# A change to a kernel

A Trainium2 kernel in raw Bass. Each change is traced through the code before it is run; then its result is given, and at the end why.

## The inputs

The reference program's inputs, by name, type and shape:

~~~text
x: float32 [2, 1024, 256]
ctx_1024: float32 [2, 154, 256]
fside_Bx16xSxS2_0: float32 [2, 16, 1024, 154]
mask_Bx16xSxS2_bk1: bool [2, 16, 1024, 154]
L0_attn_W_to: float32 [128, 256]
L0_attn_log_decay: float32 [64]
L0_attn_frequencies: float32 [64]
L0_attn_W_from: float32 [256, 128]
L0_attn_ln1_g: float32 [256]
L0_attn_ln1_b: float32 [256]
L0_attn_ln3_g: float32 [256]
L0_attn_ln3_b: float32 [256]
L0_attn_W_ffn1: float32 [1024, 256]
L0_attn_b_ffn1: float32 [1024]
L0_attn_W_ffn2: float32 [256, 1024]
L0_attn_b_ffn2: float32 [256]
L0_xattn_Wq: float32 [256, 256]
L0_xattn_bq: float32 [256]
L0_xattn_Wk: float32 [256, 256]
L0_xattn_bk: float32 [256]
L0_xattn_Wv: float32 [256, 256]
L0_xattn_bv: float32 [256]
L0_xattn_Wo: float32 [256, 256]
L0_xattn_bo: float32 [256]
L0_ffn_w1: float32 [1024, 256]
L0_ffn_conv_w: float32 [1024, 1, 3]
L0_ffn_conv_b: float32 [1024]
L0_ffn_w2: float32 [256, 1024]
L1_attn_Q: float32 [64, 256, 16]
L1_attn_K: float32 [64, 256, 16]
L1_attn_V: float32 [64, 256, 16]
L1_attn_W: float32 [256, 64, 16]
L1_xattn_q_weights: float32 [256, 16, 64]
L1_xattn_k_weights: float32 [256, 16, 64]
L1_xattn_v_weights: float32 [256, 16, 64]
L1_xattn_g_weights: float32 [256, 16, 64]
L1_xattn_g_bias: float32 [16, 64]
L1_xattn_o_weights: float32 [16, 64, 256]
L1_xattn_o_bias: float32 [256]
L1_ffn_w_gate: float32 [768, 256]
L1_ffn_w_up: float32 [768, 256]
L1_ffn_w_down: float32 [256, 768]
~~~

## The kernel

This version passes the check below. Parts that the changes do not touch are left out, as marked.

~~~python
from contextlib import ExitStack
import numpy as np
import concourse.bass as bass
from concourse import mybir
F32 = mybir.dt.float32
F32R = mybir.dt.float32r
BF16 = mybir.dt.bfloat16
U8 = mybir.dt.uint8
ALU = mybir.AluOpType
ACT = mybir.ActivationFunctionType
AX = mybir.AxisListType
P = 128
B, S, D = 2, 1024, 256
N = B * S
NT = N // P
BT = S // P
# ... lines 17 to 35 left out
class Stage:
    def __init__(self, prog, name, n=1, fence=True):
        self.prog, self.name, self.n, self.fence = prog, name, n, fence
        self.queue = {e: [] for e in ENGINES}
        self.signals = dict.fromkeys(ENGINES, 0)
        prog.stages.append(self)
        self.debug = {}
    def step(self, eng, fn, *waits, mark=None):
        self.queue[eng].append((waits, fn, None, mark))
        self.signals[eng] += 1
        return Token(self, eng, self.signals[eng])
    def join(self):
        for e in ENGINES:
            self.queue[e].append((dict(self.signals), None, None, "join"))
    def group(self, name):
        return Group(self.prog.sem(name), self)
    def dma(self, eng, group, fn, *waits):
        group.count += 1
        self.queue[eng].append((waits, fn, group, None))
    def pe(self, fn, *w):
        return self.step("pe", fn, *w)
    def act(self, fn, *w):
        return self.step("act", fn, *w)
    def dve(self, fn, *w, mark=None):
# ... lines 60 to 70 stand in the diff
            second[k]()
            k += 1
        if later:
            later.pop(0)()
class Program:
    def __init__(self, nc, ctx):
        self.nc, self.ctx, self.stages, self.names = nc, ctx, [], 0
        self.progress = {e: self.sem("progress_" + e) for e in ENGINES}
        self.alone = {e: self.sem("alone_" + e) for e in ENGINES}
    def sem(self, name):
        self.names += 1
        return self.ctx.enter_context(self.nc.semaphore(f"{name}_{self.names}"))
    def emit(self):
        base = dict.fromkeys(ENGINES, CREDIT)
        for s in self.stages:
# ... lines 86 to 88 left out
            s.end = dict(base)
# ... lines 90 to 93 left out
    def run(self, name, eng):
        eng.sem_inc(self.progress[name], CREDIT)
        before = None
        for s in self.stages:
            if before is not None:
                for other in ENGINES:
                    if before.end[other] > CREDIT:
                        eng.wait_ge(self.progress[other], before.end[other])
            before = s
# ... lines 103 to 109 left out
    def body(self, name, eng, s, i):
        waited = {}
        held = False
# ... lines 113 to 119 left out
        for waits, fn, group, mark in s.queue[name]:
# ... lines 121 to 129 left out
            for w in waits:
                if w is None:
                    continue
                if isinstance(w, Arrival):
                    eng.wait_ge(w.sem, 16 * w.count(i))
                    held = held or s.n > 1
                    continue
                if isinstance(w, Group):
                    here = w.stage is s
                    value = 16 * w.count * ((i + 1) if here else w.stage.n)
                    if waited.get(id(w)):
                        continue
                    waited[id(w)] = True
                    held = held or here
                    eng.wait_ge(w.sem, value)
                    continue
                here = w.stage is s
                key = (w.eng, w.lag, here)
                at = w.idx if here else w.stage.base[w.eng] + (w.stage.n - 1) * w.stage.signals[w.eng] + w.idx
                if waited.get(key, -1) >= at:
                    continue
                waited[key] = at
                if here:
                    assert w.lag <= 0 or s.base[w.eng] > s.signals[w.eng] * w.lag
                    at = s.base[w.eng] + (i - w.lag) * s.signals[w.eng] + w.idx
                    held = True
                eng.wait_ge(self.progress[w.eng], at)
                if name == "sp" and here and s.n > 1:
                    eng.sem_inc(self.alone[name], 1)
            if held and s.n > 1 and (name in ("pool", "sp") or mark == "alone"):
                eng.sem_inc(self.alone[name], 1)
            held = False
            last = fn(eng, i)
            s.debug[name] = last
            if group is None:
# ... lines 165 to 167 left out
def build(nc, a, out):
    ctx = ExitStack()
    with ctx:
        ctx.enter_context(nc.allow_non_contiguous_dma(reason="small vectors, read as columns"))
        pr = Program(nc, ctx)
# ... lines 173 to 176 left out
        def cols(t, start, n):
            return t[:, bass.ds(start, n)]
        PS = ctx.enter_context(nc.psum_tensor("PS", [P, 8, 512], F32))
        X = sb("X", [P, NT * D])
# ... lines 181 to 186 left out
        xs = sb("xs", [P, D])
        st6 = sb("st6", [P, 6])
        mv = sb("mv", [P, 2])
        rstd = sb("rstd", [P, 2])
        s0 = Stage(pr, "constants")
        g_x = s0.group("load_x")
        s0.dma("sp", g_x, lambda e, i: e.dma_start(X[:, :].rearrange("p (t d) -> p t d", d=D),
# ... lines 194 to 200 left out
        s0.dve(lambda e, i: e.tensor_copy(r[:, :], X[:, 0:D]), g_x)
        def flip(st, src, dst, waits=(), banks=(6, 7), split=4):
# ... lines 203 to 206 left out
            for n, k in enumerate(range(0, len(src), split)):
# ... lines 208 to 211 left out
                def tr(e, i, part=part, ps=ps, width=width):
# ... lines 213 to 215 left out
                t = st.pe(tr, *waits, read.get(bank))
                d = dst[n]
                cp = (lambda e, i, d=d, ps=ps, m=len(part), w=width: e.copy(d, ps[0:w, 0:m * P])) if n % 2 else \
                     (lambda e, i, d=d, ps=ps, m=len(part), w=width: e.tensor_copy(d, ps[0:w, 0:m * P]))
                read[bank] = st.act(cp, t) if n % 2 else st.dve(cp, t)
                last = (last or []) + [read[bank]]
            return last
        def stats(st, src, t):
            t = st.dve(lambda e, i: e.bn_stats(st6[:, :], src), t)
# ... lines 225 to 242 stand in the diff
            scale, turn, held = norm_steps(st, t, tile)
            scale()
            turn()
            return held["end"]
        sc = ExitStack()
        with sc:
            W1T = sb("W1T", [P, DC, 4 * D], scope=sc)
            W2T = sb("W2T", [P, 8, D], scope=sc)
# ... lines 251 to 259 left out
            with lo:
# ... lines 261 to 264 left out
                st = Stage(pr, "spectral weights")
# ... lines 266 to 288 left out
                t = st.dve(lambda e, i: e.tensor_scalar(par[:, 14:15], par[:, 13:14], float(np.pi / 2), None, ALU.add), t)
# ... lines 290 to 298 left out
            def affine_flip(st, t, tile, g, dst):
                t = stats(st, r[:, :], t)
                t = st.dve(lambda e, i: e.tensor_scalar(xs[:, :], r[:, :], mv[:, 0:1], rstd[:, 1:2], ALU.subtract, ALU.mult), t)
                def tr(e, i):
                    for c in range(DC):
                        m = e.transpose(PS[:, 7, c * P:(c + 1) * P], xs[:, c * P:(c + 1) * P], ident[:, :])
                    return m
                t = st.pe(tr, t)
                for c in range(DC):
                    st.act(lambda e, i, c=c: e.activation(dst[:, c, bass.ds(tile(i) * P, P)], PS[:, 7, c * P:(c + 1) * P], ACT.Identity,
                                                          scale=lnc[:, g + c:g + c + 1], bias=lnc[:, g + 2 + c:g + 3 + c]), t)
            st = Stage(pr, "first norm", NT)
            t = st.dve(lambda e, i: e.tensor_copy(r[:, :], cols(X, i * D, D)))
            affine_flip(st, t, lambda i: i, 0, XT)
            st = Stage(pr, "spectral input")
            for k in range(2):
# ... lines 315 to 323 left out
                ti = st.act(lambda e, i, k=k, sl=sl: e.mul(vr[:, sl], PS[:, 2 + k, :], par[:, 10:11]), t)
                tr_ = st.act(lambda e, i, k=k, sl=sl: e.mul(vi[:, sl], PS[:, k, :], par[:, 11:12]), t)
                st.dve(lambda e, i, k=k, sl=sl: e.scalar_tensor_tensor(vr[:, sl], PS[:, k, :], par[:, 9:10], vr[:, sl], ALU.mult, ALU.add), tr_)
                st.dve(lambda e, i, k=k, sl=sl: e.scalar_tensor_tensor(vi[:, sl], PS[:, 2 + k, :], par[:, 9:10], vi[:, sl], ALU.mult, ALU.add), tr_)
# ... lines 328 to 331 left out
            st = Stage(pr, "recurrence setup")
            t = st.pool(lambda e, i: e.memset(sq[:, :, :], 0.0))
            first = sq[:, 0, :].rearrange("p (t k) -> p t k", k=6)
            second = sq[:, 1, :].rearrange("p (t k) -> p t k", k=6)
            for dst, col in ((first[:, :, 0], 8), (first[:, :, 3], 8), (second[:, :, 0], 12), (second[:, :, 3], 7)):
                t = st.dve(lambda e, i, dst=dst, col=col: e.tensor_scalar(dst, dst, par[:, col:col + 1], None, ALU.add), t)
            st = Stage(pr, "recurrence", S // C)
            t = None
            for v, slot in ((vr, 2), (vi, 5)):
                t = st.dve(lambda e, i, v=v, slot=slot: e.tensor_copy(second[:, 0:C, slot], cols(v, i * C, C)))
            for k in range(C):
                d0 = bass.AP(sq, 6 * k + 5, [[2 * W, P], [-1, 6]])
                d1 = bass.AP(sq, W + 6 * k, [[2 * W, P], [1, 6]])
                t = st.dve(lambda e, i, d0=d0, d1=d1: e.tensor_tensor_scan(nx[:, :], d0, d1, 0.0, ALU.mult, ALU.add), t)
                o = bass.AP(sq, 6 * k + 7, [[2 * W, P], [W, 2], [3, 2]])
                t = st.dve(lambda e, i, o=o: e.tensor_scalar(o, bass.AP(nx, 2, [[6, P], [0, 2], [3, 2]]), 10.0, -10.0, ALU.min, ALU.max), t)
            st.dve(lambda e, i: e.tensor_copy(cols(vr, i * C, C), second[:, 1:C + 1, 1]), t, mark="alone")
            st.dve(lambda e, i: e.tensor_copy(cols(vi, i * C, C), second[:, 1:C + 1, 4]), t)
            st.dve(lambda e, i: e.tensor_copy(sq[:, :, 1:5:3], sq[:, :, 6 * C + 1:6 * C + 5:3]), t)
            zs = sb("zs", [P, P], scope=sc)
            for b in range(B):
                st = Stage(pr, "from spectrum", BT)
# ... lines 354 to 356 left out
                t = st.dve(lambda e, i, b=b: e.scalar_tensor_tensor(r[:, :], PS[:, 0, 0:D], 0.1, cols(X, (i + b * BT) * D, D), ALU.mult, ALU.add), t)
                st.pool(lambda e, i, b=b: e.tensor_tensor(cols(X, (i + b * BT) * D, D), cols(X, (i + b * BT) * D, D), r[:, :], ALU.add), t)
                affine_flip(st, t, lambda i, b=b: i + b * BT, 4, XT)
            hT = sb("hT", [P, 8, 512], scope=sc)
            b2s = sb("b2s", [P, D], scope=sc)
            st = Stage(pr, "bias")
            st.dve(lambda e, i: e.tensor_scalar(b2s[:, :], b2r[:, :], 0.1, None, ALU.mult))
            st = Stage(pr, "gelu network", N // 512)
            free, made = [None] * 3, []
            for k in range(8):
# ... lines 367 to 370 left out
                t = st.pe(mm, free[k % 3])
                free[k % 3] = st.act(lambda e, i, k=k: e.activation(hT[:, k, :], PS[:, k % 3, :], ACT.Gelu, bias=b1c[:, k:k + 1]), t)
            made = free[7 % 3]
            t = None
            for q in range(4):
# ... lines 376 to 380 left out
                tx = st.pool(lambda e, i, q=q: e.tensor_tensor(cols(X, (i * 4 + q) * D, D), cols(X, (i * 4 + q) * D, D), b2s[:, :], ALU.add), t)
                t = st.dve(lambda e, i, q=q: e.scalar_tensor_tensor(r[:, :], PS[:, 4, 0:D], 0.1, cols(X, (i * 4 + q) * D, D), ALU.mult, ALU.add), t, tx)
                t = norm(st, t, lambda i, q=q: i * 4 + q)
        KT = S2 - P
        ctxT = sb("ctxT", [P, DC, B * S2])
        with ExitStack() as lo:
            cm = sb("cm", [P, B, D], scope=lo)
            ct = sb("ct", [P, B, D], scope=lo)
            st = Stage(pr, "context")
# ... lines 390 to 403 left out
        def cross(name, dv, WQ, WK, WV, WO, load, qcol, kcol, vrow, orow, gate=None, bias=None, mask=None, qscale=1.0):
            hp = P // dv
            M = H // hp
            with ExitStack() as sc:
# ... lines 408 to 414 left out
                sS = sb(name + "S", [P, H, S2], scope=sc)
# ... lines 416 to 420 left out
                PT = sb(name + "PT", [P, 20, P], scope=sc)
                yT = sb(name + "yT", [P, M, P], scope=sc)
                if gate:
                    gT = sb(name + "gT", [P, M, P], scope=sc)
                if bias is not None:
                    bs = sb(name + "bs", [P, H, S2], scope=sc)
                    mk = sb(name + "mk", [P, H, S2], U8, scope=sc)
                st = Stage(pr, name + " setup")
                st.pool(lambda e, i: e.memset(Pt[:, :, :], 0.0))
                st.dve(lambda e, i: e.tensor_reduce(hm[:, :], ident[:, :].rearrange("p (h k) -> p h k", h=hp), AX.X, ALU.add))
                def batch(b):
                    st = Stage(pr, name + " keys")
# ... lines 433 to 435 left out
                    for m in range(M):
# ... lines 437 to 441 left out
                        if kcol is None:
# ... lines 443 to 448 left out
                    for k in range(0, E, 512):
# ... lines 450 to 461 left out
                        for j in range(hp):
                            n = nh // hp
                            dst = Vm[:, h0 + j:h0 + nh:hp, j * dv:(j + 1) * dv]
                            src = PS[:, bank, 0:w].rearrange("p (m j v) -> p m j v", j=hp, v=dv)[:, :, j, :]
                            if vrow is None:
                                st.dve(lambda e, i, dst=dst, src=src: e.tensor_copy(dst, src), t, zv)
                            else:
                                vb = vrow[:, 0:w].rearrange("p (m j v) -> p m j v", j=hp, v=dv)[:, :, j, :]
                                st.dve(lambda e, i, dst=dst, src=src, vb=vb: e.tensor_tensor(dst, src, vb, ALU.add), t, zv)
                        for h in range(h0, h0 + nh):
                            blk = h // 4 if dv == 16 else h // hp
                            j = h % 4
                            dst = Vt[32 * j:32 * j + KT, blk, (h % hp) * dv:(h % hp + 1) * dv]
                            src = PS[0:KT, bank + 1, (h - h0) * dv:(h - h0 + 1) * dv]
                            if vrow is None:
                                st.act(lambda e, i, dst=dst, src=src: e.copy(dst, src), t, zt)
                            else:
                                vb = vrow[0:KT, h * dv:(h + 1) * dv]
                                st.dve(lambda e, i, dst=dst, src=src, vb=vb: e.tensor_tensor(dst, src, vb, ALU.add), t, zt)
                    arrived = {}
                    def fetch(st, tile, group, *waits):
                        st.dma("sp", group, lambda e, i: e.dma_start(bs[:, :, :], bias[b, :, bass.ds(tile(i) * P, P), :].rearrange("h q k -> q h k")), *waits)
                        st.dma("sp", group, lambda e, i: e.dma_start(mk[:, :, :], mask[b, :, bass.ds(tile(i) * P, P), :].rearrange("h q k -> q h k")), *waits)
                    halves = range((M + 3) // 4)
                    def project(st, tile, W, dst, hf, bank, evac, *waits):
                        ms = list(range(hf * 4, min(M, hf * 4 + 4)))
                        def mm(e, i):
                            for q, m in enumerate(ms):
                                for c in range(DC):
# ... lines 491 to 503 stand in the diff
                            tq[hf] = project(st, tile, WQ, qT, hf, 0, ev, tq.get(hf - 1))
                        pieces = [(m, j, min(3, hp - j)) for m in range(M) for j in range(0, hp, 3)]
                        def scores(n, m, j, w):
                            bank = 1 + n % 3
                            h0 = m * hp + j
                            src = PS[:, bank, 0:w * S2]
                            own = sS[:, h0:h0 + w, :]
                            t = st.pe(lambda e, i: e.matmul(src, qT[:, m, :], Kbd[:, m, j * S2:(j + w) * S2], start=True, stop=True), tq[m // 4], free[n % 3])
                            if bias is not None:
                                bb = bs[:, h0:h0 + w, :].rearrange("p h k -> p (h k)")
                                t = free[n % 3] = last["bias"] = st.dve(lambda e, i: e.tensor_tensor(own.rearrange("p h k -> p (h k)"), src, bb, ALU.add), t, ready)
                                src3 = own
                            else:
                                src3 = src.rearrange("p (h k) -> p h k", h=w)
                            t = st.dve(lambda e, i: e.tensor_reduce(nm[:, h0:h0 + w], src3, AX.X, ALU.max, negate=True), t)
                            for h in range(w):
                                te = st.act(lambda e, i, h=h: e.activation(sS[:, h0 + h, :], src3[:, h, :], ACT.Exp, bias=nm[:, h0 + h:h0 + h + 1], accum_out=sm[:, h0 + h:h0 + h + 1]), t)
                            if bias is None:
# ... lines 522 to 527 stand in the diff
                            if mask is not None:
                                t = last["mask"] = st.dve(lambda e, i: e.tensor_tensor(sS[:, h0:h1, :], sS[:, h0:h1, :], mk[:, h0:h1, :], ALU.mult), t, ready)
                            rb = lambda w: bass.AP(rl, h0, [[H, P], [1, 8], [0, w]])
                            st.pool(lambda e, i: e.tensor_tensor(Pm[:, h0:h1, :], sS[:, h0:h1, 0:P], rb(P), ALU.mult), t, tr_, flipped)
                            st.pool(lambda e, i: e.tensor_tensor(Pt[:, h0:h1, 0:KT], sS[:, h0:h1, P:S2], rb(KT), ALU.mult), t, tr_, flipped)
                        steps = []
                        for n, (m, j, w) in enumerate(pieces):
                            if j == 0 and m % 4 == 0:
                                steps.append(lambda m=m: queries(m // 4))
                            steps.append(lambda n=n, m=m, j=j, w=w: scores(n, m, j, w))
                            if m * hp + j + w in (8, H):
                                steps.append(lambda h0=m * hp + j + w - 8: normalise(h0))
# ... lines 540 to 547 stand in the diff
                        def turn(n):
                            bank = 4 + n % 2
                            srcs = [Pm[:, 4 * n + q, :] if n < 4 else Pt[:, 4 * q:4 * q + 4, :].rearrange("p h k -> p (h k)") for q in range(4)]
                            def tr(e, i):
                                for q, x in enumerate(srcs):
                                    y = e.transpose(PS[:, bank, q * P:(q + 1) * P], x, ident[:, :])
                                return y
                            t = st.pe(tr, free.get(bank))
                            if n == 4:
                                carry["flipped"] = t
                            dst = PT[:, 4 * n:4 * n + 4, :].rearrange("p n q -> p (n q)")
                            if n % 2:
                                free[bank] = st.act(lambda e, i: e.copy(dst, PS[:, bank, :]), t)
                            else:
                                free[bank] = st.dve(lambda e, i: e.tensor_copy(dst, PS[:, bank, :]), t)
                            pts.append(free[bank])
                        def values(hf):
                            bank = 4 + hf
                            def pv(e, i):
                                for q, m in enumerate(range(hf * 4, min(M, hf * 4 + 4))):
                                    o = PS[:, bank, q * P:(q + 1) * P]
                                    for j in range(hp):
                                        e.matmul(o, Vm[:, m * hp + j, :], PT[:, m * hp + j, :], start=j == 0, stop=False)
                                    if dv == 16:
                                        for t4 in (2 * m, 2 * m + 1):
                                            x = e.matmul(o, Vt[:, t4, :], PT[:, 16 + t4, :], start=False, stop=t4 == 2 * m + 1)
                                    else:
                                        x = e.matmul(o, Vt[:, m, :], PT[:, 16 + m // 2, :], start=False, stop=True)
                                return x
                            t = st.pe(pv, *pts)
                            ms = slice(hf * 4, min(M, hf * 4 + 4))
                            w = (ms.stop - ms.start) * P
                            dst = yT[:, ms, :].rearrange("p m q -> p (m q)")
                            if gate:
                                ty.append(st.dve(lambda e, i: e.tensor_tensor(dst, PS[:, bank, 0:w], gT[:, ms, :].rearrange("p m q -> p (m q)"), ALU.mult), t, tg[hf]))
                            else:
                                ty.append(st.dve(lambda e, i: e.tensor_copy(dst, PS[:, bank, 0:w]), t))
                        def out_():
                            T = lambda i: tile(i) + b * BT
                            tx = st.pool(lambda e, i: e.tensor_tensor(cols(X, T(i) * D, D), cols(X, T(i) * D, D), orow[:, :], ALU.add))
                            def oproj(e, i):
                                for m in range(M):
# ... lines 590 to 601 stand in the diff
                        fetch(st, lambda i: 0, gb)
                        more = lambda st, tile: lambda *t: fetch(st, tile, gb, *t)
                        at = lambda count: Arrival(gb, count)
# ... lines 605 to 619 stand in the diff
            wT = {k: sb("x0" + k + "T", [P, DC, D], scope=sc) for k in ("Wq", "Wk", "Wv", "Wo")}
            raw = {k: sb("x0" + k, [P, DC, D], scope=sc) for k in ("Wq", "Wk", "Wv", "Wo")}
            colv = sb("x0col", [P, 6], scope=sc)
            bvr = sb("x0bv", [P, D], scope=sc)
            bor = sb("x0bo", [P, D], scope=sc)
            st = Stage(pr, "cross attention 0 weights")
            g = st.group("load_cross0")
            for k in raw:
# ... lines 628 to 636 left out
            cross("x0", 16, lambda c, m: wT["Wq"][:, c, m * P:(m + 1) * P], lambda c, m: wT["Wk"][:, c, m * P:(m + 1) * P],
                  lambda c, k, w: wT["Wv"][:, c, :], lambda m: wT["Wo"][:, m, :], None, colv[:, 4:6], colv[:, 2:4], bvr, bor, qscale=0.25)
# ... lines 639 to 641 left out
        def ternary_network(sc):
# ... lines 643 to 647 left out
            with ExitStack() as lo:
# ... lines 649 to 651 left out
                st = Stage(pr, "ternary weights")
# ... lines 653 to 659 left out
                for n in range(2):
# ... lines 661 to 664 left out
                    t = st.dve(lambda e, i, n=n: e.tensor_scalar(wj[:, :], wr[n][:, :], wsc[:, 4 + n:5 + n], MAGIC, ALU.mult, ALU.add), t)
                    t = st.dve(lambda e, i, n=n: e.tensor_scalar(wj[:, :], wj[:, :], MAGIC + 1, MAGIC - 1, ALU.min, ALU.max), t)
                    prev = t = st.dve(lambda e, i, n=n: e.tensor_scalar(wi[n][:, :], wj[:, :], MAGIC, None, ALU.subtract), t)
# ... lines 668 to 691 left out
            def first_product(b):
                st = Stage(pr, "ternary first product", BT)
                T = lambda i, b=b: i + b * BT
                t = st.dve(lambda e, i: e.tensor_reduce(am[:, :], cols(X, T(i) * D, D), AX.X, ALU.max, apply_absolute_value=True))
                ts, td = row_scale(st, t, s4, am[:, :], wsc[:, 2:3], 0, None)
                t = st.dve(lambda e, i: e.tensor_scalar(r[:, :], cols(X, T(i) * D, D), s4[:, 2:3], MAGIC, ALU.mult, ALU.add), ts)
                t = st.dve(lambda e, i: e.tensor_scalar(xi[:, :], r[:, :], MAGIC, None, ALU.subtract), t)
                def tr(e, i):
# ... lines 700 to 702 left out
                tt = st.pe(tr, t)
# ... lines 704 to 706 left out
                for hf in range(2):
                    def mm(e, i, hf=hf):
                        for q in range(4):
                            k = hf * 4 + q
                            for c in range(DC):
                                m = e.matmul(PS[:, hf, q * P:(q + 1) * P], w1i[:, c, k * P:(k + 1) * P], xiT[:, c, :], start=c == 0, stop=c == DC - 1)
                        return m
                    t = st.pe(mm, ti)
                    st.dve(lambda e, i, hf=hf, b=b: e.tensor_tensor(hb[:, hf * 4:hf * 4 + 4, b, bass.ds(1 + i * P, P)], PS[:, hf, :].rearrange("p (k q) -> p k q", q=P),
# ... lines 716 to 722 left out
            def second_product(b):
                st = Stage(pr, "convolution", S // 512)
                free = [None, None]
                for k in range(EC):
                    y = cv[:, k % 2, :]
                    t = st.act(lambda e, i, k=k, y=y, b=b: e.activation(y, hb[:, k, b, bass.ds(1 + i * 512, 512)], ACT.Identity, scale=cw[:, k, 1:2], bias=cw[:, k, 3:4]), free[k % 2])
                    t = st.dve(lambda e, i, k=k, y=y, b=b: e.scalar_tensor_tensor(y, hb[:, k, b, bass.ds(i * 512, 512)], cw[:, k, 0:1], y, ALU.mult, ALU.add), t)
                    t = st.dve(lambda e, i, k=k, y=y, b=b: e.scalar_tensor_tensor(y, hb[:, k, b, bass.ds(2 + i * 512, 512)], cw[:, k, 2:3], y, ALU.mult, ALU.add), t)
                    ts = free[k % 2] = st.act(lambda e, i, k=k, y=y: e.activation(hs[:, k, :], y, ACT.Silu), t)
                t = ts
                tprev = None
                def tile(q, t, tprev):
                    qs = slice(q * P, (q + 1) * P)
                    def tr(e, i, qs=qs):
                        for k in range(EC):
                            m = e.transpose(PS[:, k // 4, (k % 4) * P:(k % 4 + 1) * P], hs[:, k, qs], ident[:, :])
                        return m
                    t = st.pe(tr, t, tprev)
                    t = st.dve(lambda e, i: e.tensor_reduce(am[:, :], PS[:, 0:2, :], AX.XY, ALU.max, apply_absolute_value=True), t)
                    ts, td = row_scale(st, t, s5[:, q, :], am[:, :], wsc[:, 3:4], 0, None)
                    t = spread(st, ts, s5[:, q, 2:3], 5)
                    t = st.act(lambda e, i: e.copy(rsb[:, :], PS[:, 5, 0:P]), t)
                    t = st.dve(lambda e, i, qs=qs: e.tensor_tensor(hm_[:, :, :], hs[:, :, qs], bass.AP(rsb, 0, [[P, P], [0, EC], [1, P]]), ALU.mult), t)
                    t = st.dve(lambda e, i: e.tensor_scalar(hq[:, :, :], hm_[:, :, :], MAGIC, MAGIC, ALU.add, ALU.subtract), t)
                    def mm(e, i):
                        for k in range(EC):
                            m = e.matmul(PS[:, 4, 0:D], hq[:, k, :], w2i[:, k, :], start=k == 0, stop=k == EC - 1)
                        return m
                    t = st.pe(mm, t)
                    T = lambda i, b=b, q=q: i * 4 + q + b * BT
                    t = st.dve(lambda e, i, q=q, T=T: e.scalar_tensor_tensor(r[:, :], PS[:, 4, 0:D], s5[:, q, 3:4], cols(X, T(i) * D, D), ALU.mult, ALU.add), t)
                    return norm(st, t, T)
# ... lines 755 to 761 left out
        def causal_attention(sc):
            YT = sb("YT", [P, HP, S], scope=sc)
            WzT = sb("WzT", [P, HP, D], scope=sc)
            ys = sb("ys", [P, HP, P], scope=sc)
            def output(b):
                st = Stage(pr, "causal output", BT)
                T = lambda i: i + b * BT
# ... lines 769 to 774 left out
                t = st.dve(lambda e, i: e.scalar_tensor_tensor(r[:, :], PS[:, 0, 0:D], 1.0 / 16, cols(X, T(i) * D, D), ALU.mult, ALU.add), t)
                norm(st, t, T)
            with ExitStack() as inner:
                wqkv = [sb(f"w{k}T", [P, DC, H * 64], scope=inner) for k in "qkv"]
                with ExitStack() as lo:
# ... lines 780 to 782 left out
                    st = Stage(pr, "causal weights")
# ... lines 784 to 788 left out
                    def prep(k, c, hf, bank):
                        v = raw[k][:, :].rearrange("q (d h) -> q h d", h=H)
                        def tr(e, i):
                            for q in range(8):
                                m = e.transpose(PS[:, bank, q * 64:(q + 1) * 64], v[:, hf * 8 + q, c * P:(c + 1) * P], ident[0:64, 0:64])
                            return m
                        t = st.pe(tr, g, used.get(bank))
                        dst = wqkv[k][:, c, hf * 512:(hf + 1) * 512]
                        used[bank] = (st.act(lambda e, i: e.copy(dst, PS[:, bank, :]), t) if bank % 2 else
                                      st.dve(lambda e, i: e.tensor_copy(dst, PS[:, bank, :]), t))
                    for n, (k, c, hf) in enumerate((k, c, hf) for k in range(3) for c in range(DC) for hf in range(2)):
                        prep(k, c, hf, n % 4)
# ... lines 801 to 806 left out
                for s in range(2):
                    sets.append({
# ... lines 809 to 813 left out
                        "V": sb(f"V{s}", [P, BT, P], scope=inner),
                    })
                vT = sb("vT", [P, S], scope=inner)
                nmx = sb("nmx", [P, 2, BT, 2], scope=inner)
                nm16 = sb("nm16", [P, 2, BT], scope=inner)
# ... lines 819 to 823 left out
                st = Stage(pr, "causal setup")
# ... lines 825 to 832 left out
                def prepare(st, b, pair, u, carry):
                    free = {6: carry.get(6), 7: carry.get(7)}
                    read = carry.get("read" + u["name"])
                    turn = [0]
# ... lines 837 to 839 left out
                    def bank_():
                        turn[0] += 1
                        return 6 + turn[0] % 2
                    def weights():
                        for k in range(3):
                            tw.append(st.act(lambda e, i, k=k: e.copy(wp[:, k, :, :], wqkv[k][:, :, bass.ds(pair(i) * P, P)]), carry.get("projected")))
                    def project(k, blk):
# ... lines 847 to 852 left out
                        t = carry["projected"] = st.pe(mm, tw[k], free[bank])
                        if k == 2:
                            free[bank] = done["v", blk] = st.act(lambda e, i: e.copy(vT[:, sl], PS[:, bank, :]), t, carry.get("turned"))
                            return
                        for h in range(2):
                            src = PS[h * 64:h * 64 + 64, bank, :]
                            if k == 0:
                                for half in range(2):
                                    th = st.act(lambda e, i, h=h, half=half, src=src: e.copy(u["qhi"][half * 64:half * 64 + 64, h, sl], src), t, read)
                                free[bank] = done["q", blk] = st.dve(lambda e, i, h=h, src=src: e.tensor_tensor(
                                    u["q2"][0:64, h, sl], src, u["qhi"][h * 64:h * 64 + 64, h, sl].bitcast(F32), ALU.subtract), th, read)
                            else:
                                th = st.act(lambda e, i, h=h, src=src: e.copy(u["khl"][0:64, h, sl], src), t, read)
                                th = st.act(lambda e, i, h=h, src=src: e.copy(u["k2"][0:64, h, sl], src), t, read)
                                free[bank] = done["k", blk] = st.dve(lambda e, i, h=h, src=src: e.tensor_tensor(
                                    u["khl"][64:P, h, sl], src, u["khl"][0:64, h, sl].bitcast(F32), ALU.subtract), th, read)
                    def values_(hf):
                        bank = bank_()
                        def tr(e, i):
                            for q in range(4):
                                m = e.transpose(PS[:, bank, q * P:(q + 1) * P], vT[:, (hf * 4 + q) * P:(hf * 4 + q + 1) * P], ident[:, :])
                            return m
                        t = carry["turned"] = st.pe(tr, done["v", hf], free[bank])
                        free[bank] = carry["values"] = st.act(lambda e, i: e.copy(u["V"][:, hf * 4:hf * 4 + 4, :].rearrange("p j v -> p (j v)"), PS[:, bank, :]), t, read)
                    def maximum(h, qt, part):
# ... lines 878 to 885 left out
                        t = st.pe(mm, done["q", qt // 4], done["k", part], free[bank])
                        done["m", h] = free[bank] = st.dve(lambda e, i: e.tensor_reduce(nmx[:, h, qt, part:part + 1], PS[:, bank, 0:k1 - k0], AX.X, ALU.max, negate=True), t, carry.get(("nmx", h)))
                    def maxima(h):
                        bank = bank_()
                        t = carry["nmx", h] = st.dve(lambda e, i: e.tensor_reduce(nm16[:, h, :], nmx[:, h, :, :], AX.X, ALU.min), done["m", h], carry.get(("nm16", h)))
                        t = carry["nm16", h] = st.pe(lambda e, i: e.transpose(PS[0:BT, bank, 0:P], nm16[:, h, :], ident[:, :]), t, free[bank])
                        free[bank] = carry["maxima"] = st.dve(lambda e, i: e.tensor_tensor(
                            u["q2"][64:64 + BT, h, :].rearrange("p (t q) -> p t q", q=P),
                            bass.AP(PS, bank * 512, [[8 * 512, BT], [0, BT], [1, P]]), bass.AP(ident, 0, [[P, BT], [1, BT], [0, P]]), ALU.mult), t, read)
                        carry[6], carry[7] = free[6], free[7]
                    out_ = [lambda: (weights(), project(0, 0))]
                    out_ += [lambda k=k, blk=blk: project(k, blk) for k, blk in ((1, 0), (2, 0), (0, 1), (1, 1), (2, 1))]
                    out_ += [lambda hf=hf: values_(hf) for hf in range(2)]
                    for h in range(2):
                        out_ += [lambda h=h, qt=qt, part=part: maximum(h, qt, part) for qt in range(BT) for part in range(1 + (qt >= 4))]
                        out_.append(lambda h=h: maxima(h))
                    return out_
                def attend(st, b, pair, u, carry):
                    free = carry.setdefault("free", [None] * 4)
                    used = carry.setdefault("used", [[] for _ in range(6)])
                    ready = [carry.get("maxima"), carry.get("values")]
                    summed = carry.setdefault("summed", {})
                    held = {}
                    sums = {}
                    def scores(qb, j, n):
                        c0 = max(0, (j - 4 * qb) * P)
                        q0, q1 = qb * 512 + c0, (qb + 1) * 512
                        for h in range(2):
# ... lines 914 to 923 left out
                            t = st.pe(mm, free[bank], *ready)
                            t = free[bank] = held[h] = st.act(lambda e, i, bank=bank, slot=slot: e.activation(px[:, slot, o], PS[:, bank, o], ACT.Exp, scale=1.0 / 256), t, *used[slot])
                            dst, src = sp_[:, qb, h, o], px[:, slot, o]
                            used[slot] = []
                        return [held[0], held[1]]
                    def add(qb, j, n, ts):
                        c0 = max(0, (j - 4 * qb) * P)
                        for h in range(2):
                            adder = (st.pool, st.dve)[h]
                            slot, before = 2 * (n % 3) + h, 2 * ((n - 1) % 3) + h
                            dst, src, one = sp_[:, qb, h, c0:512], px[:, slot, c0:512], px[:, before, c0:512]
                            if j == 0 and qb == 0:
                                sums[h] = adder(lambda e, i, h=h, slot=slot: e.tensor_copy(sp_[:, 0, h, 0:P], px[:, slot, 0:P]), ts[h], summed.get(0))
                                used[slot].append(sums[h])
                            elif j == 1:
                                sums[h] = adder(lambda e, i, dst=dst, src=src, one=one: e.tensor_tensor(dst, one, src, ALU.add), ts[h], summed.get(qb))
# ... lines 940 to 944 left out
                    def values(qb, j, n, ts, first):
                        c0 = max(0, (j - 4 * qb) * P)
                        def mm(e, i):
                            for h in range(2):
                                m = e.matmul(PS[h * 64:(h + 1) * 64, 4, c0:512], u["V"][:, j, h * 64:(h + 1) * 64], px[:, 2 * (n % 3) + h, c0:512],
                                             start=j == 0, stop=j == 4 * qb + 3, skip_group_check=True)
                            return m
                        t = st.pe(mm, *ts, first)
                        for h in range(2):
                            used[2 * (n % 3) + h].append(t)
                        return t
                    state = {"n": carry.get("n", 0), "y": carry.get("y")}
                    waiting = []
                    def turn(qb, j):
                        ts = scores(qb, j, state["n"])
                        if waiting:
                            add(*waiting[-1])
                        waiting.append((qb, j, state["n"], ts))
                        if len(waiting) > 2:
                            values(*waiting.pop(0), state["y"])
                        state["n"] += 1
                    def close(qb):
                        add(*waiting[-1])
                        while waiting:
                            ty = values(*waiting.pop(0), state["y"])
# ... lines 970 to 974 left out
                        dst = lambda i: YT[:, bass.ds(pair(i), 1), qb * 512:(qb + 1) * 512].rearrange("p o q -> p (o q)")
# ... lines 976 to 989 left out
                    out_ = []
# ... lines 991 to 1012 left out
        def cross_attention_1(sc):
# ... lines 1014 to 1025 left out
            cross("x1", 64, lambda c, m: w["q"][:, c, m * P:(m + 1) * P], lambda c, m: w["k"][:, c, m * P:(m + 1) * P],
                  lambda c, k, n: w["v"][:, c, k:k + n], lambda m: wo[:, m, :], None, None, None, None, bor,
                  gate=(lambda c, m: w["g"][:, c, m * P:(m + 1) * P], gcol),
# ... lines 1029 to 1033 left out
        def swiglu_network(sc):
            wT = {k: sb(f"f{k}T", [P, DC, IC * P], scope=sc) for k in ("gate", "up")}
# ... lines 1036 to 1089 left out
            free = [None] * 4
# ... lines 1091 to 1172 left out
~~~

## The check

Each version is built for the chip and then run in the instruction-level simulator with its race detector on. The run must end, and the outputs must be finite and agree with the reference within bounds. A version can fail by a data race, a semaphore race, a deadlock, NaN or inf, wrong values, a read of memory that it has not written, or a refusal by the build. The simulator fills memory that was never written with NaN and refuses most reads of bytes that still belong to an earlier tile.

## Change 1, to the kernel above

~~~diff
--- before.py
+++ after.py
@@ -60,11 +60,11 @@
         return self.step("dve", fn, *w, mark=mark)
     def pool(self, fn, *w):
         return self.step("pool", fn, *w)
-def weave(first, second, spare=0, later=()):
+def weave(first, second, lead=0, spare=0, later=()):
     n, m = len(first), len(second)
     i = k = 0
     while i < n or k < m:
-        if k >= m or (i < n and i * m <= k * (n - spare)):
+        if k >= m or (i < n and (i - lead) * m <= k * (n - spare - lead)):
             first[i]()
             i += 1
         else:
@@ -225,18 +225,18 @@
             t = st.dve(lambda e, i: e.bn_aggr(mv[:, :], st6[:, :]), t, mark="alone")
             t = st.pool(lambda e, i: e.tensor_scalar(rstd[:, 0:1], mv[:, 1:2], 1e-5, None, ALU.add), t)
             return st.pool(lambda e, i: e.tensor_tensor(rstd[:, 1:2], rstd[:, 0:1], neghalf[:, :], ALU.pow), t)
-        def norm_steps(st, t, tile):
+        def norm_steps(st, t, tile, turned=lambda: None):
             held = {}
             def scale():
                 s = stats(st, r[:, :], t() if callable(t) else t)
-                held["t"] = s = st.dve(lambda e, i: e.tensor_scalar(xs[:, :], r[:, :], mv[:, 0:1], rstd[:, 1:2], ALU.subtract, ALU.mult), s)
+                held["t"] = s = st.dve(lambda e, i: e.tensor_scalar(xs[:, :], r[:, :], mv[:, 0:1], rstd[:, 1:2], ALU.subtract, ALU.mult), s, turned())
                 st.pool(lambda e, i: e.tensor_copy(cols(X, tile(i) * D, D), xs[:, :]), s)
             def turn():
                 def tr(e, i):
                     for c in range(DC):
                         m = e.transpose(PS[:, 7, c * P:(c + 1) * P], xs[:, c * P:(c + 1) * P], ident[:, :])
                     return m
-                s = st.pe(tr, held["t"])
+                s = held["turned"] = st.pe(tr, held["t"])
                 held["end"] = st.act(lambda e, i: e.copy(XT[:, :, bass.ds(tile(i) * P, P)], PS[:, 7, 0:D].rearrange("p (c q) -> p c q", c=DC)), s)
             return scale, turn, held
         def norm(st, t, tile):
@@ -491,13 +491,15 @@
                                     x = e.matmul(PS[:, bank, q * P:(q + 1) * P], W(c, m), XT[:, c, bass.ds((tile(i) + b * BT) * P, P)], start=c == 0, stop=c == DC - 1)
                             return x
                         t = st.pe(mm, *waits)
+                        if evac is None:
+                            return st.act(lambda e, i: e.mul(dst[:, ms[0]:ms[-1] + 1, :].rearrange("p m q -> p (m q)"), PS[:, bank, 0:len(ms) * P], qscale), t)
                         for q, m in enumerate(ms):
                             r_ = st.act(lambda e, i, q=q, m=m: evac(e, dst[:, m, :], PS[:, bank, q * P:(q + 1) * P], m), t)
                         return r_
                     def probabilities(st, tile, carry, ready=None, after=None):
                         tq, free, last = {}, [None] * 3, {}
                         if qcol is None:
-                            ev = lambda e, d, s, m: e.mul(d, s, qscale)
+                            ev = None
                         else:
                             ev = lambda e, d, s, m: e.activation(d, s, ACT.Identity, scale=qscale, bias=qcol[:, m:m + 1])
                         def queries(hf):
@@ -522,6 +524,8 @@
                                 free[n % 3] = te
                             last["exp"] = te
                         def normalise(h0):
+                            while carry["turns"]:
+                                carry["turns"].pop(0)()
                             h1 = h0 + 8
                             t, flipped = last["exp"], carry["flipped"]
                             tr_ = st.dve(lambda e, i: e.reciprocal(rl[:, h0:h1], sm[:, h0:h1]), t)
@@ -540,8 +544,8 @@
                         if after:
                             steps.append(lambda: after(last["bias"], last["mask"]))
                         return steps
-                    def result(st, tile, carry):
-                        free, pts, tg, ty, left = {}, [], {}, [], {}
+                    def result(st, tile, carry, before=None):
+                        free, pts, tg, ty = {}, [], {}, []
                         def gates(hf):
                             WG, gcol = gate
                             tg[hf] = project(st, tile, WG, gT, hf, 6, lambda e, d, s, m: e.activation(d, s, ACT.Sigmoid, bias=gcol[:, m:m + 1]), tg.get(hf - 1))
@@ -590,12 +594,27 @@
                                     x = e.matmul(PS[:, 7, D:2 * D], yT[:, m, :], WO(m), start=m == 0, stop=m == M - 1)
                                 return x
                             t = st.pe(oproj, *ty)
-                            left["t"] = st.dve(lambda e, i: e.tensor_tensor(r[:, :], PS[:, 7, D:2 * D], cols(X, T(i) * D, D), ALU.add), t, tx)
-                        scale, flipx, _ = norm_steps(st, lambda: left["t"], lambda i: tile(i) + b * BT)
-                        nothing = lambda: None
-                        return [lambda n=n: turn(n) for n in range(5)] + ([lambda hf=hf: gates(hf) for hf in halves] if gate else []) + \
-                            [lambda hf=hf: values(hf) for hf in halves] + \
-                            [out_, scale, nothing, nothing, flipx]
+                            carry["r"] = st.dve(lambda e, i: e.tensor_tensor(r[:, :], PS[:, 7, D:2 * D], cols(X, T(i) * D, D), ALU.add), t, tx, carry.get("scaled"))
+                        carry["turns"] = [lambda n=n: turn(n) for n in range(5)]
+                        def next_turn():
+                            if carry["turns"]:
+                                carry["turns"].pop(0)()
+                        steps = [next_turn] * 5 + ([lambda hf=hf: gates(hf) for hf in halves] if gate else []) + \
+                            [lambda hf=hf: values(hf) for hf in halves] + [out_]
+                        if before:
+                            scale, flipx = settle(st, before, carry)
+                            steps.insert(1, scale)
+                            steps.insert(5, flipx)
+                        return steps
+                    def settle(st, tile, carry):
+                        scale, flipx, held = norm_steps(st, lambda: carry.get("r"), lambda i: tile(i) + b * BT, lambda: carry.get("turned"))
+                        def first():
+                            scale()
+                            carry["scaled"] = held["t"]
+                        def second():
+                            flipx()
+                            carry["turned"] = held["turned"]
+                        return first, second
                     st = Stage(pr, name + " first tile")
                     if bias is not None:
                         gb = st.group(name + "_bias_and_mask")
@@ -605,15 +624,20 @@
                     else:
                         more = lambda st, tile: None
                         at = lambda count: None
-                    weave(probabilities(st, lambda i: 0, {"flipped": None}, at(lambda i: 2), more(st, lambda i: 1)), [])
-                    st = Stage(pr, name + " attention", BT - 2)
+                    weave(probabilities(st, lambda i: 0, {"flipped": None, "turns": []}, at(lambda i: 2), more(st, lambda i: 1)), [])
+                    st = Stage(pr, name + " second tile")
                     carry = {}
-                    weave(result(st, lambda i: i, carry), probabilities(st, lambda i: i + 1, carry, at(lambda i: 2 * i + 4), more(st, lambda i: i + 2)))
+                    weave(result(st, lambda i: 0, carry), probabilities(st, lambda i: 1, carry, at(lambda i: 4), more(st, lambda i: 2)), lead=2)
+                    st = Stage(pr, name + " attention", BT - 3)
+                    carry = {}
+                    weave(result(st, lambda i: i + 1, carry, lambda i: i), probabilities(st, lambda i: i + 2, carry, at(lambda i: 2 * i + 6), more(st, lambda i: i + 3)), lead=2, spare=2)
                     st = Stage(pr, name + " last tiles")
                     carry = {}
-                    weave(result(st, lambda i: BT - 2, carry), probabilities(st, lambda i: BT - 1, carry, at(lambda i: 2 * BT)))
+                    weave(result(st, lambda i: BT - 2, carry, lambda i: BT - 3), probabilities(st, lambda i: BT - 1, carry, at(lambda i: 2 * BT)), lead=2)
                     st = Stage(pr, name + " last tile")
-                    weave(result(st, lambda i: BT - 1, {}), [])
+                    carry = {}
+                    for step in result(st, lambda i: BT - 1, carry, lambda i: BT - 2) + list(settle(st, lambda i: BT - 1, carry)):
+                        step()
                 for b in range(B):
                     batch(b)
         def cross_attention_0(sc):
~~~

### Trace

1. The diff, in order.
   - `weave` gains `lead`, which shifts the ratio between the two lists.
   - `norm_steps` gains `turned()`, an extra wait on the DVE write of `xs`, and stores `held["turned"]`.
   - `project` with `evac is None` makes one ACT `mul` over all `ms`, reading PSUM bank `bank`; `ev = None` when `qcol is None`.
   - `normalise` first drains `carry["turns"]`.
   - `result` puts `turn(0..4)` in `carry["turns"]`, drops its own norm, and takes `before` to insert `scale` and `flipx` of the preceding tile.
   - `settle` is new; it touches `r`, `xs`, `st6`, `mv`, `rstd`, X, PS bank 7 columns 0:256, and XT.
   - Stages become first tile, second tile, attention (BT - 3 = 5 trips), last tiles, last tile.

2. Tile coverage, BT = 8. First: probabilities 0. Second: result 0, probabilities 1. Attention i = 0..4: result 1..5, settle 0..4, probabilities 2..6. Last tiles: result 6, settle 5, probabilities 7. Last tile: result 7, settle 6, then settle 7. Each tile gets one result and one settle.

3. Bias arrivals. Each fetch makes two DMAs. The first stage fetches tile 0 and then tile 1 after reads, so tile 0 needs count 2. The second stage waits for 4 and fetches tile 2. Attention trip i waits for 2i+6: 6 at i = 0, 14 at i = 4, and fetches i+3, the last being tile 7. Last tiles wait for 2*BT = 16, which is 8 tiles times 2. The counts agree. Group counting at build is not used by an `Arrival`. Reuse of `gb` for batch 1 creates a new group through `st.group`. In the attention stage, `fetch` waits on `last["bias"]` and `last["mask"]` of the same trip, so the old tile's reads finish first.

4. Does draining in `normalise` order PT correctly? `result` is called before `probabilities` in each `weave` that has both, so `carry["turns"]` exists there; the first tile passes `"turns": []` itself. `carry["flipped"]` is set by `turn(4)`; `normalise(0)` drains all five turns and then reads `carry["flipped"]`. After the drain, `normalise` has `t, flipped = last["exp"], carry["flipped"]`, so the key is present. Pm and Pt writes wait on the last transpose, and PE matmuls complete in order. `next_turn` afterwards finds an empty list. `values` appends `*pts`; all five must have been popped before it: five `next_turn` steps precede it. This closes.

5. Insert positions. Base steps: turns at 0..4, gates, values, out_. `insert(1, scale)` gives turn, scale, turn, turn, turn, turn. `insert(5, flipx)` puts `flipx` before the fifth turn: index 0 turn, 1 scale, 2..4 turns, 5 flipx, 6 turn. Then gates, values, out_. `scale` precedes `flipx`, so `held["t"]` exists.

6. Which wait orders `scale`'s read of `r`? In attention, `settle` runs at step 1, before `out_` sets `carry["r"]`, so `carry.get("r")` is None while tracing. The write was in the previous trip, or in the previous stage at i = 0. At a stage start, `run` emits `eng.wait_ge(self.progress[other], before.end[other])` for all engines, which covers i = 0. For trips i > 0 the loop body's boundary is in left-out lines 103 to 119. The existing design points to a lag of trips or a full barrier: `free` in the recurrence and gelu stages resets to None at every trip, with no cross-trip wait. For example "recurrence" starts `t = None`, copies into `second`, and gelu writes PS banks 0..2 while the previous trip's readers may run. Those need a trip boundary, so passing code shows one; its body cannot be read here.

7. With that boundary, within a trip: `scale` reads `r` in `bn_stats` and in the `tensor_scalar`. `out_` writes `r` after `carry.get("scaled")`, which is `held["t"]`, the `tensor_scalar` DVE token. `bn_stats` precedes it through the chain. The write-after-read closes.

8. Writes of X. `scale` pool-copies xs to tile T-1, while `out_` reads and writes tile T. Columns differ. Tile T-1's X was read in the prior trip's `out_`. The `tx` pool add is in the prior trip too.

9. `xs` hazards. In one trip `scale` writes `xs`; pool reads it and PE transposes it. The next write is in the next trip. In the last tile stage there are two settles in one stage. The second `scale` writes `xs` waiting on `s` and `carry.get("turned")`, the first `flipx` transpose. The pool copy of `xs` by the first settle is another reader. The chain `s` for the second settle is `stats`' return, a pool token issued later on pool than the copy. Waiting on a pool progress value includes earlier pool increments, because the count is cumulative, and the copy stands earlier in the pool queue. That count closes it.

10. `st6`, `mv`, `rstd` in the second settle. `bn_stats` waits for `carry["r"]`, the DVE token of out_'s write. `rstd[:, 0:1]` is written by pool after `bn_aggr`; its old reader, the first `tensor_scalar`, precedes `bn_aggr` in DVE order and is covered by `scaled`, waited on before the `r` write. `mv` written by `bn_aggr` follows pool's read of old `mv`: the first `tensor_scalar` waited on pool, and `r`'s write waited on it. Ordered.

11. Bank 7. The `flipx` transpose writes PS[:, 7, 0:256]; ACT copies it to XT. `oproj` writes PS[:, 7, 256:512]. Before this change `oproj` came before the norm's transpose, and the chain oproj → DVE read → stats → xs → transpose ordered bank access. Now `flipx` comes first and `oproj` afterwards: `t = st.pe(oproj, *ty)`. Does `oproj` wait for ACT's copy from bank 7? `ty` holds DVE tokens of `values`; these wait on `pts`, and `pts` includes `turn(1)` and `turn(3)`, both ACT copies. In the steps, `turn(4)` follows `flipx`, and it is evacuated by DVE (`n % 2` = 0). `turn(3)` is at step 4, before `flipx`.

12. Can another ACT token cover the copy? With `gate` (x1), gates follow `flipx` and `values` waits on `tg[hf]`, an ACT token after the flip copy in ACT order, so cumulative counting closes x1. Gate matmuls use `project(..., hf, 6, ...)`, bank 6 for hf 0 and 1. For x0 there is no gate. `values` waits on `pts` only, where the latest ACT token is `turn(3)`. But `normalise` may drain turns, possibly after `flipx`, which matters for x0.

13. x0 interleave: hp = 8, M = 2, pieces per m are (0,3),(3,3),(6,2), so 6 pieces. Steps: queries(0), scores 0,1,2, normalise(0), scores 3,4,5, normalise(8): m = 9 in all. Bias is None, and `after` if returned is None. First list: 5 turns + halves 1 + out_ + 2 = 9. Attention has lead 2, spare 2: condition (i-2)*9 <= k*5. k = 0: i = 0,1,2 run (turn 0, scale, turn 1), then queries. k = 1: (3-2)*9 = 9 > 5, scores 0. k = 2: 9 <= 10, turn 2 (i = 3). 18 > 10, scores 1. k = 3: 18 > 15, scores 2. k = 4: 18 <= 20, i = 4 runs turn 3; 27 > 20, normalise(0) drains turn 4. k = 5: 27 > 25, scores 3. k = 6: 27 <= 30, i = 5 flipx. 36 > 30, scores 4; k = 7: 36 > 35, scores 5; k = 8: 36 <= 40, i = 6 empty; 45 > 40, normalise(8). Then values(0) and out_.

14. So in x0 attention, `turn(4)` precedes `flipx`, and no ACT token after the flip copy is in `pts`. PE waits before `oproj`: scores 4 and 5 wait on `free[n % 3]`, which for bias None is `te` of scores 1 and 2, ACT tokens earlier than or around scores 1 and 2, before the flip copy. `values` DVE reads wait on PE only. DVE's own waits: `normalise(8)` has `reciprocal` wait on `last["exp"]`, the ACT token of scores 5, issued after the flip copy. It is on the DVE queue before `values`' `tensor_copy`. DVE is a strict FIFO and its wait sits ahead of the copy, so the `ty` token implies ACT passed scores 5's exp, and hence the flip copy. `oproj` waits on `ty`. This orders x0 attention.

15. x0 last tiles: lead 2, spare 0, condition (i-2)*9 <= k*7. k = 2: i = 3; k = 3: i = 4 (18 <= 21); k = 4: i = 5 (27 <= 28), flipx before normalise(0). `normalise(0)` and `normalise(8)` wait on exp tokens; normalise(8) is k = 8, while i = 8 (out_) needs 54 <= 7k, k = 8: 54 <= 56, so values (i = 7: 45 <= 49, k = 7) and out_ are issued before normalise(8). Scores 3..5 at k = 5..7: their DVE `tensor_reduce` waits on PE; PE's score matmul waits on `free[n % 3]`. Scores 3 waits on scores 0's exp, scores 4 on scores 1, scores 5 on scores 2, all before flipx. The `reciprocal` in normalise(0), k = 4, waits on scores 2's exp, traced before `flipx` (k = 3). `turn(4)` drained there is DVE. Thus `ty` implies ACT only up to scores 2's exp and turn 3.

16. x0 last tile: no probabilities. turns, scale, ..., flipx, turn(4), values, oproj; `pts` has ACT tokens of turns 1 and 3 only. `oproj`'s PE matmul into bank 7 has no wait for the flip copy, an ACT read of the same bank. The Trainium skill's PSUM page says a TensorE write and a ScalarE read of one bank × quadrant collide even at disjoint columns. Columns 0:256 are read and 256:512 written, all partitions. The `flipx` transpose itself follows the long scale chain, so PE then does turn 4's transposes, waits for DVE's copy, runs the values matmuls, and waits for DVE again; ACT has only the flip copy. Nothing orders it, though timing favours ACT.

17. Does a stage boundary or `held["end"]` close it? `second` keeps `held["turned"]`, a PE token, and drops `end`. The second settle in the last tile transposes into bank 7 columns 0:256 again, waiting only on `held["t"]` (DVE, via pool, DVE, PE). No ACT token is among them, so the previous XT copy's read and this write of the same bytes are also unordered. That is an overlap in bytes, in both x0 and x1's stage shape (x1's gates close it there).

18. Other places. The `ev = None` merge: `ms` for x1 are 4 heads, dst [P,4,128], 512 columns, one bank; `r_`'s token covers all. `mul` is legal from PSUM. The second tile has no settle, so its `r` is read in the attention stage after the barrier.

19. Forecast: tile coverage, arrivals, `r` and `xs` are ordered. The x0 last-tile stage leaves ACT's copy out of bank 7 unordered with both `oproj` and the second flip on PE. A detector that follows semaphores should report this data race before any value differs.

Verdict before the run: it fails with a data race (chance of passing: 17 in 100).

### Result

The version failed with a data race.

~~~text
PsumBankConflict: PSUM bank conflict (core 0): PE WRITE(PS) and the earlier Activation READ(PS) both use PSUM bank 7, partitions 0-31, and nothing orders them: the earlier instruction is Activation instruction #300 and engine PE is only synchronized with Activation instructions through #299.
Prior Instruction I-5836 : ACT TensorCopy wait:S[progress_pe_1]>=499 out=[dt.float32@XT_set+640:[[4096, 128], [2048, 2], [1, 128]]] in=[dt.float32@PS_set+3584:[[4096, 128], [1, 256]]]  update:S[progress_act_2]++1
Current Instruction I-701 :  PE Matmult wait:S[progress_dve_3]>=2799 out=[dt.float32@PS_set+3840:[[4096, 128], [1, 256]]] in=[dt.float32@x0WoT_set:[[512, 128], [1, 256]], dt.float32@x0yT_set:[[256, 128], [1, 128]]] start_tensor_calc=True stop_tensor_calc=False tile_size=(128, 128) tile_position=(0, 0) 
~~~

## Trying a fix

Step 15 found this gap: `XT_set+640` is tile 5, `BT - 3`, so Activation #300 is the flip copy in "last tiles". The PE write at `PS_set+3840` is `oproj`, whose DVE wait, 2799, carries Activation only through #299. `oproj` needs that copy's token.

~~~diff
--- before.py
+++ after.py
@@ -594,5 +594,5 @@
                                     x = e.matmul(PS[:, 7, D:2 * D], yT[:, m, :], WO(m), start=m == 0, stop=m == M - 1)
                                 return x
-                            t = st.pe(oproj, *ty)
+                            t = st.pe(oproj, *ty, carry.get("settled"))
                             carry["r"] = st.dve(lambda e, i: e.tensor_tensor(r[:, :], PS[:, 7, D:2 * D], cols(X, T(i) * D, D), ALU.add), t, tx, carry.get("scaled"))
                         carry["turns"] = [lambda n=n: turn(n) for n in range(5)]
@@ -615,4 +615,5 @@
                             flipx()
                             carry["turned"] = held["turned"]
+                            carry["settled"] = held["end"]
                         return first, second
                     st = Stage(pr, name + " first tile")
~~~

`flipx` is always traced before `out_`, so the token exists wherever a tile is settled, and the copy depends only on earlier PE work, so no cycle forms. The second flip of "last tile" follows `oproj` in PE order and is covered too. No signal count or space changes. The remaining risk is a fault that the first one hid, in the x1 loop or in left-out lines. Chance of passing: 86 in 100.

The patched version passed the check.

The run confirms the added wait through all stages of x0 and x1 in the simulator; the patched version was not run on a chip. It cures the fault and gives up only an overlap that the bank rule forbids. In x1 and the x0 attention loop the order was already there. The forecast's "`flipx` is always traced before `out_`" is false: in "last tile" the second settle follows `out_`, as its next sentence assumes.

## Why change 1 failed

The Trainium skill's PSUM page gives the deciding rule: a TensorE write and a ScalarE read may not meet in one bank and quadrant, even at disjoint columns. Before the change, `out_` came ahead of the norm of the same tile, so the chain through `r` and `xs` ordered the bank. On a chip an overlap gives `PSUM_COLLISION` and mostly wrong read data; not run.

The trace in hindsight. The forecast was right. Step 15 decided it: its weave count holds on recounting and leaves PE knowing ACT only to scores 2's exp. Step 19 places the fault in "The x0 last-tile stage"; the reported pair is in "last tiles", though the last tile lacked the same wait.

Step 18 is false in "`ms` for x1 are 4 heads": they are 4 blocks of 2 heads, so 8 heads.

Step 6 rested on left-out lines for the trip boundary, and it names a `free` in the recurrence stage, where the printed code has only `t = None`. Step 16's "timing favours ACT" was a guess.

Step 10 is false in naming the first `tensor_scalar` as the reader of `rstd[:, 0:1]`: that instruction reads `rstd[:, 1:2]`, and the pool `pow` reads `rstd[:, 0:1]`. The orderings it concludes are not affected.

The second fault, step 17's second flip over the bytes that the XT copy reads, was never reached by the failing run. The patched version lacks it, because `oproj` on PE waits for `settled` before that flip. The failing run stopped before x1 and says nothing about its `xs` and `r` orderings; the patched version keeps their waits and passes.

To carry over. When a change moves a transpose and its evacuation by ACT or DVE ahead of a matmul into the same PSUM bank and quadrant, check that the matmul's waits, direct or through another engine, reach that evacuation in every stage's interleave, even where the columns are disjoint.
